# Replacing the weights' low halves by mismatch counts on VectorE, with a raw fp32 fallback product

A Trainium2 kernel in raw Bass, reviewed for correctness before it was run.

## The reference

~~~python
import numpy as np
import jax
import jax.numpy as jnp
def _softmax(x, axis=-1):
    return jax.nn.softmax(x, axis=axis)
def _gelu(x):
    return jax.nn.gelu(x, approximate=True)
def _silu(x):
    return jax.nn.silu(x)
def _sigmoid(x):
    return jax.nn.sigmoid(x)
def _layernorm(x, axis=-1, eps=1e-05):
    m = jnp.mean(x, axis=axis, keepdims=True)
    v = jnp.var(x, axis=axis, keepdims=True)
    return (x - m) / jnp.sqrt(v + eps)
def _scatter_add(tgt, idx, src, axis=0):
    return tgt.at[idx].add(src)
def _segment_sum(src, seg, n):
    return jax.ops.segment_sum(src, seg, n)
kernel_name = 'mk_sandwich_d1_jaxref_r8_614a85'
def setup_inputs(seed: int=0):
    np.random.seed(seed)
    _w = jnp.asarray
    def _L0_attn_setup():
        import jax, jax.numpy as jnp
        import numpy as np
        DIM = 128
        key = jax.random.key(seed)
        kx, kw = jax.random.split(key)
        x = jax.random.normal(kx, (4, 256, DIM), dtype=jnp.float32)
        W_qkv = jax.random.normal(kw, (3 * DIM, DIM), dtype=jnp.float32) * DIM ** (-0.5)
        return {'x': x, 'W_qkv': W_qkv}
    _L0_attn_in = _L0_attn_setup()
    def _L0_ffn_setup():
        import jax, jax.numpy as jnp
        import numpy as np
        D_IN, D_HID = (128, 512)
        def _ternary(key, shape):
            return jax.random.randint(key, shape, -1, 2).astype(jnp.float32)
        def _tlin(x, w, s):
            return jnp.einsum('bsi,oi->bso', x, w) * s
        key = jax.random.key(seed)
        ks = jax.random.split(key, 12)
        inv = lambda fan: 1.0 / np.sqrt(fan).astype(np.float32)
        return {'x': jax.random.normal(ks[0], (4, 256, D_IN), dtype=jnp.float32), 'w1_w': _ternary(ks[1], (D_HID, D_IN)), 'w1_s': jax.random.uniform(ks[2], (D_HID,), dtype=jnp.float32) * inv(D_IN), 'w2_w': _ternary(ks[3], (D_HID, D_IN)), 'w2_s': jax.random.uniform(ks[4], (D_HID,), dtype=jnp.float32) * inv(D_IN), 'h1_w': _ternary(ks[5], (D_HID, D_HID)), 'h1_s': jax.random.uniform(ks[6], (D_HID,), dtype=jnp.float32) * inv(D_HID), 'h2_w': _ternary(ks[7], (D_HID, D_HID)), 'h2_s': jax.random.uniform(ks[8], (D_HID,), dtype=jnp.float32) * inv(D_HID), 'w3_w': _ternary(ks[9], (D_IN, D_HID)), 'w3_s': jax.random.uniform(ks[10], (D_IN,), dtype=jnp.float32) * inv(D_HID)}
    _L0_ffn_in = _L0_ffn_setup()
    _d = {'L0_attn_x': _L0_attn_in['x'], 'L0_attn_W_qkv': _L0_attn_in['W_qkv'], 'L0_ffn_w1_w': _L0_ffn_in['w1_w'], 'L0_ffn_w1_s': _L0_ffn_in['w1_s'], 'L0_ffn_w2_w': _L0_ffn_in['w2_w'], 'L0_ffn_w2_s': _L0_ffn_in['w2_s'], 'L0_ffn_h1_w': _L0_ffn_in['h1_w'], 'L0_ffn_h1_s': _L0_ffn_in['h1_s'], 'L0_ffn_h2_w': _L0_ffn_in['h2_w'], 'L0_ffn_h2_s': _L0_ffn_in['h2_s'], 'L0_ffn_w3_w': _L0_ffn_in['w3_w'], 'L0_ffn_w3_s': _L0_ffn_in['w3_s']}
    _x0 = _d['L0_attn_x']
    _d['L0_attn_x'] = jax.random.normal(jax.random.fold_in(jax.random.key(seed), 1), (8, 256, 128), dtype=_x0.dtype)
    del _x0
    return _d
def reference(L0_attn_x, L0_attn_W_qkv, L0_ffn_w1_w, L0_ffn_w1_s, L0_ffn_w2_w, L0_ffn_w2_s, L0_ffn_h1_w, L0_ffn_h1_s, L0_ffn_h2_w, L0_ffn_h2_s, L0_ffn_w3_w, L0_ffn_w3_s):
    def _L0_attn_ref(x, W_qkv):
        import jax, jax.numpy as jnp
        import numpy as np
        DIM = 128
        qkv = jnp.einsum('bnd,ed->bne', x, W_qkv)
        B, N, _ = qkv.shape
        qkv = qkv.reshape(B, N, 3, DIM).transpose(2, 0, 1, 3)
        q, k, v = (qkv[0], qkv[1], qkv[2])
        scale = DIM ** (-0.5)
        attn = jnp.einsum('bnd,bmd->bnm', q * scale, k)
        attn = jax.nn.softmax(attn, axis=-1)
        out = jnp.einsum('bnm,bmd->bnd', attn, v)
        return out
    def _L0_ffn_ref(x, w1_w, w1_s, w2_w, w2_s, h1_w, h1_s, h2_w, h2_s, w3_w, w3_s):
        import jax, jax.numpy as jnp
        import numpy as np
        D_IN, D_HID = (128, 512)
        def _ternary(key, shape):
            return jax.random.randint(key, shape, -1, 2).astype(jnp.float32)
        def _tlin(x, w, s):
            return jnp.einsum('bsi,oi->bso', x, w) * s
        h = jax.nn.silu(_tlin(x, w1_w, w1_s)) * _tlin(x, w2_w, w2_s)
        h = jax.nn.gelu(_tlin(h, h1_w, h1_s), approximate=False)
        h = jax.nn.gelu(_tlin(h, h2_w, h2_s), approximate=False)
        return _tlin(h, w3_w, w3_s)
    x = L0_attn_x
    x = x + _layernorm(_L0_attn_ref(_layernorm(x, axis=-1), L0_attn_W_qkv), axis=-1)
    x = x + _layernorm(_L0_ffn_ref(_layernorm(x, axis=-1), L0_ffn_w1_w, L0_ffn_w1_s, L0_ffn_w2_w, L0_ffn_w2_s, L0_ffn_h1_w, L0_ffn_h1_s, L0_ffn_h2_w, L0_ffn_h2_s, L0_ffn_w3_w, L0_ffn_w3_s), axis=-1)
    return x
_drawn_inputs = setup_inputs
def setup_inputs(seed=0):
    import zlib
    import numpy as np
    out = dict(_drawn_inputs(seed))
    spreads = {}
    factors = {}
    for name, (base, spread) in spreads.items():
        noise = np.random.default_rng([zlib.crc32(name.encode()), seed]).standard_normal(out[name].shape)
        drawn = base * np.exp(spread * noise) if base else spread * noise
        out[name] = jnp.asarray(drawn.astype(out[name].dtype))
    for name, factor in factors.items():
        out[name] = (out[name] * factor).astype(out[name].dtype)
    return out
~~~

## The kernel before

This version passed the check below.

Parts that the change does not touch are left out, as marked.

~~~python
from contextlib import ExitStack
import numpy as np
import concourse.bass as bass
from concourse import mybir
P = 128
BATCHES, SEQ, D = 8, 256, 128
HID = 512
TILES = BATCHES * SEQ // P
TB = 4
TOK = TB * P
BLOCKS = TILES // TB
LAST = BLOCKS - 1
KT = HID // P
EPS = 1e-5
SCALE = float(D) ** -0.5
WARM = (8, 10, 6, 4, 4, 4, 12, 2)
S_W1, S_W2, S_H1, S_H2, S_W3 = 0, KT, 2 * KT, 3 * KT, 4 * KT
N_SCALES = 4 * KT + 1
def sandwich_kernel(nc, x, w_attn, w12, h1, h2, w3, scales, out):
    f32, f32r = mybir.dt.float32, mybir.dt.float32r
    ACT, ALU = mybir.ActivationFunctionType, mybir.AluOpType
    AX = mybir.AxisListType.X
# ... lines 23 to 25 left out
    with ctx:
        def sb(name, shape, dt=f32):
            return ctx.enter_context(nc.sbuf_tensor(name, shape, dt))
        def bank(name):
            return ctx.enter_context(nc.psum_tensor(name, [P, 512], f32))
        def sem(name):
            return ctx.enter_context(nc.semaphore(name))
        wa_raw = sb("wa_raw", [P, 3 * D])
        w12_raw = sb("w12_raw", [P, 2 * HID])
        h1_raw, h2_raw = sb("h1_raw", [P, KT, HID]), sb("h2_raw", [P, KT, HID])
        w3_raw = sb("w3_raw", [P, KT * D])
        sc = sb("sc", [P, N_SCALES])
        qk = sb("qk", [P, D])
        qk_hi, qk_lo = sb("qk_hi", [P, D], f32r), sb("qk_lo", [P, D], f32r)
        wv_hi, wv_lo = sb("wv_hi", [P, D], f32r), sb("wv_lo", [P, D], f32r)
        w12_hi, w12_lo = sb("w12_hi", [P, 2 * HID], f32r), sb("w12_lo", [P, 2 * HID], f32r)
        h1_hi, h1_lo = sb("h1_hi", [P, KT, HID], f32r), sb("h1_lo", [P, KT, HID], f32r)
        h2_hi, h2_lo = sb("h2_hi", [P, KT, HID], f32r), sb("h2_lo", [P, KT, HID], f32r)
        w3_hi, w3_lo = sb("w3_hi", [P, KT * D], f32r), sb("w3_lo", [P, KT * D], f32r)
        ident = sb("ident", [P, P])
        minus_half = sb("minus_half", [P, TB])
        ones = sb("ones", [P, 1])
        warm = sb("warm", [P, 512], mybir.dt.bfloat16)
        lo_abs = sb("lo_abs", [P, KT * HID])
        lo_sums = sb("lo_sums", [P, 4])
        flags = sb("flags", [1, 4])
        W12, H1, H2, W3 = range(4)
        FLAG_GROUPS = ((W12, H1 + 1), (H2, W3 + 1))
        POOL_A1, POOL_A2, POOL_A3 = 3, 3, 3
        xs = sb("xs", [P, TILES, D])
        x1 = sb("x1", [P, TILES, D])
        outs = sb("outs", [P, TILES, D])
        xn = sb("xn", [P, TB, D])
        xn2 = sb("xn2", [P, TB, D])
        probs = sb("probs", [P, TB, SEQ])
        y_n = sb("y_n", [P, TB, D])
        v_hi, v_lo = sb("v_hi", [P, TB, D], f32r), sb("v_lo", [P, TB, D], f32r)
# ... lines 63 to 83 left out
        F = [bank(f"F{i}") for i in range(4)]
        A = [bank(f"A{i}") for i in range(4)]
        x_loaded = [sem(f"x_loaded{b}") for b in range(BLOCKS)]
        wa_loaded, w12_loaded, sc_loaded = sem("wa_loaded"), sem("w12_loaded"), sem("sc_loaded")
        h1_loaded, h2_loaded, w3_loaded = sem("h1_loaded"), sem("h2_loaded"), sem("w3_loaded")
        warm_ready = sem("warm_ready")
        zeroed, ident_ready = sem("zeroed"), sem("ident_ready")
        qk_summed, qk_copied, qk_split, qk_ready = sem("qk_summed"), sem("qk_copied"), sem("qk_split"), sem("qk_ready")
        wv_split, wv_ready = sem("wv_split"), sem("wv_ready")
        w12_split, w12_ready = sem("w12_split"), sem("w12_ready")
        h1_split, h1_ready = sem("h1_split"), sem("h1_ready")
        h2_split, h2_ready = sem("h2_split"), sem("h2_ready")
        w3_split, w3_ready = sem("w3_split"), sem("w3_ready")
        lo_sums_ready, flags_in_psum, flags_ready = sem("lo_sums_ready"), sem("flags_in_psum"), sem("flags_ready")
        chain = sem("vector_chain")
        x1_shifted, y_centred = sem("x1_shifted"), sem("y_centred")
        var_ready = [sem(f"var_ready{i}") for i in range(4)]
        rstd_ready = [sem(f"rstd_ready{i}") for i in range(4)]
        xn_ready, xT_in_psum, xT_hi_ready, xT_ready = sem("xn_ready"), sem("xT_in_psum"), sem("xT_hi_ready"), sem("xT_ready")
        gT_in_psum, gT_hi_ready, gT_ready = sem("gT_in_psum"), sem("gT_hi_ready"), sem("gT_ready")
        v_in_psum, v_hi_ready, v_ready = sem("v_in_psum"), sem("v_hi_ready"), sem("v_ready")
        scores_ready, max_ready, probs_ready, sums_ready = sem("scores_ready"), sem("max_ready"), sem("probs_ready"), sem("sums_ready")
        pT_in_psum, pT_hi_ready, pT_ready = sem("pT_in_psum"), sem("pT_hi_ready"), sem("pT_ready")
# ... lines 107 to 116 left out
        y_shift_ready, yn_ready, out_ready, out_stored = sem("y_shift_ready"), sem("yn_ready"), sem("out_ready"), sem("out_stored")
        def on_pool(b, slices):
            return slices - (b == LAST)
        def a1_lo_done(b, o):
# ... lines 121 to 127 left out
        def _(sp):
# ... lines 129 to 133 left out
            load_x(1)
            sp.dma_start(w12_raw[:, :], w12).then_inc(w12_loaded, 16)
            sp.dma_start(sc[:, :], scales).then_inc(sc_loaded, 16)
            sp.dma_start(h1_raw[:, :, :], h1.rearrange("(k p) o -> p k o", p=P)).then_inc(h1_loaded, 16)
            load_x(2)
            sp.dma_start(h2_raw[:, :, :], h2.rearrange("(k p) o -> p k o", p=P)).then_inc(h2_loaded, 16)
            load_x(3)
            sp.dma_start(w3_raw[:, :], w3).then_inc(w3_loaded, 16)
            for b in range(LAST):
                sp.wait_ge(out_ready, b + 1)
# ... lines 144 to 147 left out
                sp.dma_start(out_view[:, 2 * LAST + g, :],
                             outs[:, TB * LAST + 2 * g:TB * LAST + 2 * g + 2, :].rearrange("p j d -> p (j d)")).then_inc(out_stored, 16)
            sp.wait_ge(out_stored, 16 * (BLOCKS + 1))
        @block.gpsimd
        def _(pool):
            nc.gpsimd.memset(warm[:, :], 0.0).then_inc(warm_ready, 1)
            nc.gpsimd.memset(ident[:, :], 0.0).then_inc(zeroed, 1)
            nc.gpsimd.memset(minus_half[:, :], -0.5).then_inc(zeroed, 1)
            nc.gpsimd.memset(ones[:, :], 1.0).then_inc(zeroed, 1)
            pool.wait_ge(zeroed, 3)
            nc.gpsimd.affine_select(out=ident[:, :], in_=ident[:, :], compare_op=ALU.not_equal, fill=1.0, base=0,
                                    pattern=[[-1, P]], channel_multiplier=1).then_inc(ident_ready, 1)
            def rsqrt(ln, b):
                pool.wait_ge(var_ready[ln], b + 1)
                nc.gpsimd.tensor_tensor(rstd[:, ln, :], ve[:, ln, :], minus_half[:, :], ALU.pow).then_inc(rstd_ready[ln], 1)
            def lo_part(b, o, dst, hi, hi_sem, full_sem, done):
                pool.wait_ge(hi_sem, KT * b + o + 1)
                pool.wait_ge(full_sem, KT * b + o + 1)
                nc.gpsimd.tensor_tensor(dst[:, o, :], act_full[:, o, :], hi[:, o, :].bitcast(f32), ALU.subtract).then_inc(done, 1)
            def last_add(b):
                pool.wait_ge(yn_ready, TB * (b + 1))
                pool.wait_ge(x1_ready, b + 1)
                nc.gpsimd.tensor_tensor(outs[:, TB * b:TB * (b + 1), :], y_n[:, :, :],
                                        x1[:, TB * b:TB * (b + 1), :], ALU.add).then_inc(out_ready, 1)
            def weights_lo(lo, raw, hi, split, n, done):
                pool.wait_ge(split, n)
                nc.gpsimd.tensor_tensor(lo, raw, hi.bitcast(f32), ALU.subtract).then_inc(done, 1)
            def h2_weights_lo(slices):
                for k in slices:
                    weights_lo(h2_lo[:, k, :], h2_raw[:, k, :], h2_hi[:, k, :], h2_split, k + 1, h2_ready)
            rsqrt(LN_X, 0)
            weights_lo(w12_lo[:, :], w12_raw[:, :], w12_hi[:, :], w12_split, 1, w12_ready)
            rsqrt(LN_X, 1)
            for k in range(KT):
                weights_lo(h1_lo[:, k, :], h1_raw[:, k, :], h1_hi[:, k, :], h1_split, k + 1, h1_ready)
            rsqrt(LN_O, 0)
            h2_weights_lo((0, 1))
            rsqrt(LN_X1, 0)
            h2_weights_lo((2, 3))
            weights_lo(w3_lo[:, :], w3_raw[:, :], w3_hi[:, :], w3_split, 1, w3_ready)
            for o in range(POOL_A1):
                lo_part(0, o, a1_lo, a1_hi, a1_hi_ready, a1_full, a1_lo_pool)
            rsqrt(LN_X, 2)
            for b in range(BLOCKS):
                if b > 0:
                    rsqrt(LN_Y, b - 1)
                for o in range(on_pool(b, POOL_A2)):
                    lo_part(b, o, a2_lo, a2_hi, a2_hi_ready, a2_full, a2_lo_pool)
                if b + 1 < BLOCKS:
# ... lines 197 to 208 left out
            for g in range(2):
                pool.wait_ge(var_ready[LN_Y], BLOCKS + g)
                nc.gpsimd.tensor_tensor(rstd[:, LN_Y, 2 * g:2 * g + 2], ve[:, LN_Y, 2 * g:2 * g + 2],
                                        minus_half[:, 0:2], ALU.pow).then_inc(rstd_ready[LN_Y], 1)
        @block.scalar
        def _(act):
            def hi_from_psum(dst, src, ready, n, done):
                act.wait_ge(ready, n)
                nc.scalar.activation(dst, src, ACT.Copy).then_inc(done, 1)
            def exps(b):
                for t in range(TB):
                    g, j = divmod(t, 2)
                    if j == 0:
                        act.wait_ge(max_ready, 2 * b + g + 1)
                    if b > 0 and t == 0:
                        act.wait_ge(pT_in_psum, 2 * b)
                        act.wait_ge(x1_ready, b)
                    nc.scalar.activation(probs[:, t, :], S_BANK[g][:, j * SEQ:(j + 1) * SEQ], ACT.Exp,
                                         bias=neg_max[:, t:t + 1], accum_out=sums[:, t:t + 1]).then_inc(probs_ready, 1)
            def front(b, part):
                if part == 0:
                    if b > 0:
                        act.wait_ge(scores_ready, 2 * b)
                    hi_from_psum(xT_hi[:, :], A[1][:, :], xT_in_psum, b + 1, xT_hi_ready)
                else:
                    hi_from_psum(gT_hi[:, :], A[1][:, :], gT_in_psum, b + 1, gT_hi_ready)
                    if b > 0:
                        act.wait_ge(oT_in_psum, b)
                    hi_from_psum(v_hi[:, :, :], A[2][:, :], v_in_psum, b + 1, v_hi_ready)
            def probs_hi(b):
                for g in range(2):
                    if b > 0 and g == 0:
                        act.wait_ge(oT_in_psum, b)
                    hi_from_psum(pT_hi[:, g, :], PT_BANK[g][:, :], pT_in_psum, 2 * b + g + 1, pT_hi_ready)
            def attention_T(b):
                act.wait_ge(oT_in_psum, b + 1)
                if b > 0:
                    act.wait_ge(o_in_psum, b)
                nc.scalar.activation(oT[:, :], A[0][:, :], ACT.Copy).then_inc(oT_ready, 1)
            def x2T(b):
                if b > 0:
                    act.wait_ge(up_in_psum, KT * b)
                hi_from_psum(x2T_hi[:, :], A[3][:, :], x2T_in_psum, b + 1, x2T_hi_ready)
            def silus(b, slices):
                for o in slices:
                    act.wait_ge(up_in_psum, KT * b + o + 1)
                    if KT * b + o >= 2:
                        act.wait_ge(a1_full, KT * b + o - 1)
                    nc.scalar.activation(silu1[:, o % 2, :], F[2 * (o % 2)][:, :], ACT.Silu,
                                         scale=sc[:, S_W1 + o:S_W1 + o + 1]).then_inc(silu_ready, 1)
            def gelu(b, o, first_scale, in_psum, slot_free, done):
                act.wait_ge(in_psum, KT * b + o + 1)
                act.wait_ge(*slot_free)
                nc.scalar.activation(act_full[:, o, :], F[o][:, :], ACT.Gelu,
                                     scale=sc[:, first_scale + o:first_scale + o + 1]).then_inc(done, 1)
            def gelu1(b, o):
                gelu(b, o, S_H1, h1_in_psum, a1_lo_done(b, o), a2_full)
            def gelu2(b, o):
                gelu(b, o, S_H2, h2_in_psum, a2_lo_done(b, o), a3_full)
            def scaled_yT(b):
                act.wait_ge(yT_in_psum, b + 1)
                if b > 0:
                    act.wait_ge(y_in_psum, b)
                nc.scalar.activation(yT[:, :], A[1][:, :], ACT.Copy, scale=sc[:, S_W3:S_W3 + 1]).then_inc(yT_ready, 1)
            def y_normalised(b):
                act.wait_ge(y_shift_ready, b + 1)
                if b > 0:
                    act.wait_ge(out_ready, b)
                for t in range(TB):
                    nc.scalar.activation(y_n[:, t, :], A[2][:, t * D:(t + 1) * D], ACT.Identity,
                                         bias=y_shift[:, t:t + 1], scale=rstd[:, LN_Y, t:t + 1]).then_inc(yn_ready, 1)
            def weights_hi(dst, raw, loaded, split):
                act.wait_ge(loaded, 16)
                nc.scalar.activation(dst, raw, ACT.Copy).then_inc(split, 1)
            def sum_of_lo(n, lo, ready, count):
                act.wait_ge(ready, count)
                if n > 0:
                    act.wait_ge(lo_sums_ready, n)
                nc.scalar.activation(lo_abs[:, 0:LO_COLUMNS[n]], lo, ACT.Abs,
                                     accum_out=lo_sums[:, n:n + 1]).then_inc(lo_sums_ready, 1)
            LO_COLUMNS = (2 * HID, KT * HID, KT * HID, KT * D)
            S_BANK = (A[3], A[0])
            PT_BANK = (A[3], A[1])
            act.wait_ge(qk_summed, 1)
            nc.scalar.activation(qk[:, :], F[0][:, 0:D], ACT.Copy, scale=SCALE).then_inc(qk_copied, 1)
            act.wait_ge(sc_loaded, 16)
            def h1_weights_hi(slices):
                for k in slices:
                    weights_hi(h1_hi[:, k, :], h1_raw[:, k, :], h1_loaded, h1_split)
            front(0, 0)
            weights_hi(w12_hi[:, :], w12_raw[:, :], w12_loaded, w12_split)
            front(0, 1)
            h1_weights_hi((0, 1))
            exps(0)
            probs_hi(0)
            h1_weights_hi((2,))
            attention_T(0)
            front(1, 0)
            h1_weights_hi((3,))
            sum_of_lo(W12, w12_lo[:, :], w12_ready, 1)
            for k in range(KT):
                weights_hi(h2_hi[:, k, :], h2_raw[:, k, :], h2_loaded, h2_split)
            front(1, 1)
            sum_of_lo(H1, h1_lo[:, :, :].rearrange("p k o -> p (k o)"), h1_ready, KT)
            weights_hi(w3_hi[:, :], w3_raw[:, :], w3_loaded, w3_split)
            x2T(0)
            silus(0, range(KT))
            sum_of_lo(H2, h2_lo[:, :, :].rearrange("p k o -> p (k o)"), h2_ready, KT)
            sum_of_lo(W3, w3_lo[:, :], w3_ready, 1)
            for b in range(BLOCKS):
                if b + 1 < BLOCKS:
                    exps(b + 1)
                    probs_hi(b + 1)
                gelu1(b, 0)
                gelu1(b, 1)
                if b + 1 < BLOCKS:
                    attention_T(b + 1)
                gelu1(b, 2)
# ... lines 327 to 347 left out
            for g in range(2):
                c = slice(g * SEQ, (g + 1) * SEQ)
                act.wait_ge(h2_in_psum, KT * BLOCKS + g)
                if g == 0:
                    act.wait_ge(*a2_lo_done(LAST, KT - 1))
                nc.scalar.activation(act_full[:, KT - 1, c], (F[3], A[3])[g][:, c], ACT.Gelu,
                                     scale=sc[:, S_H2 + KT - 1:S_H2 + KT]).then_inc(a3_full, 1)
            for g in range(2):
                c = slice(g * SEQ, (g + 1) * SEQ)
                act.wait_ge(yT_in_psum, BLOCKS + g)
                if g == 0:
                    act.wait_ge(y_in_psum, LAST)
                nc.scalar.activation(yT[:, c], A[(1, 0)[g]][:, c], ACT.Copy, scale=sc[:, S_W3:S_W3 + 1]).then_inc(yT_ready, 1)
        @block.vector
        def _(dve):
            links = [0]
            def link(ins):
                links[0] += 1
                ins.then_inc(chain, 1)
                dve.wait_ge(chain, links[0])
            def lo_part(dst, full, hi, hi_sem, n, done):
                dve.wait_ge(hi_sem, n)
                nc.vector.tensor_tensor(dst, full, hi.bitcast(f32), ALU.subtract).then_inc(done, 1)
            def statistics(ln, tiles):
                for t in range(TB):
# ... lines 373 to 377 left out
            def x_statistics(b):
                dve.wait_ge(x_loaded[b], 16)
                statistics(LN_X, lambda t: xs[:, TB * b + t, :])
                nc.vector.tensor_scalar(ve[:, LN_X, :], mv[:, LN_X, :, 1], EPS, None, ALU.add).then_inc(var_ready[LN_X], 1)
            def x_normalised(b):
                if b > 0:
                    dve.wait_ge(xT_in_psum, b)
                normalise(b, LN_X, lambda t: xs[:, TB * b + t, :], xn, xn_ready)
            def normalise(b, ln, src, dst, done):
                dve.wait_ge(rstd_ready[ln], b + 1)
                for t in range(TB):
                    nc.vector.tensor_scalar(dst[:, t, :], src(t), mv[:, ln, t, 0:1], rstd[:, ln, t:t + 1],
                                            ALU.subtract, ALU.mult).then_inc(done, 1)
            def maxima(b, batches):
                for g in batches:
                    s = (A[3], A[0])[g]
                    dve.wait_ge(scores_ready, 2 * b + g + 1)
                    if b > 0 and g == 0:
                        dve.wait_ge(probs_ready, TB * b)
                    nc.vector.tensor_reduce(neg_max[:, 2 * g:2 * g + 2], s[:, :].rearrange("p (j m) -> p j m", j=2),
                                            AX, ALU.max, negate=True).then_inc(max_ready, 1)
            def xT_part(b):
                lo_part(xT_lo[:, :], A[1][:, :], xT_hi[:, :], xT_hi_ready, b + 1, xT_ready)
# ... lines 401 to 403 left out
            def probs_lo(b):
                dve.wait_ge(probs_ready, TB * (b + 1))
                nc.vector.scalar_tensor_tensor(eps_s2[:, :], sums[:, :], EPS, sums[:, :], ALU.mult, ALU.mult).then_inc(sums_ready, 1)
                for g, s in enumerate((A[3], A[1])):
                    lo_part(pT_lo[:, g, :], s[:, :], pT_hi[:, g, :], pT_hi_ready, 2 * b + g + 1, pT_ready)
# ... lines 409 to 414 left out
            def x1_block(b):
                o = lambda t: A[3][:, t * D:(t + 1) * D]
                dve.wait_ge(rstd_ready[LN_O], b + 1)
                for t in range(TB):
                    last = nc.vector.scalar_tensor_tensor(x1[:, TB * b + t, :], o(t), rstd[:, LN_O, t:t + 1], xs[:, TB * b + t, :],
                                                          ALU.mult, ALU.add)
                last.then_inc(x1_ready, 1)
                nc.vector.tensor_tensor(o_shift[:, TB * b:TB * (b + 1)], mv[:, LN_O, :, 0], rstd[:, LN_O, :], ALU.mult)
                dve.wait_ge(x1_ready, b + 1)
                x1t = lambda t: x1[:, TB * b + t, :]
                statistics(LN_X1, x1t)
                nc.vector.tensor_scalar(ve[:, LN_X1, :], mv[:, LN_X1, :, 1], EPS, None, ALU.add).then_inc(var_ready[LN_X1], 1)
            def x1_normalised(b):
                if b > 0:
                    dve.wait_ge(x2T_in_psum, b)
                normalise(b, LN_X1, lambda t: x1[:, TB * b + t, :], xn2, xn2_ready)
            def x2T_part(b):
                lo_part(x2T_lo[:, :], A[3][:, :], x2T_hi[:, :], x2T_hi_ready, b + 1, x2T_ready)
            def gated(b, o):
                dve.wait_ge(silu_ready, KT * b + o + 1)
                if b > 0:
                    dve.wait_ge(*a3_lo_done(b - 1, o))
                nc.vector.scalar_tensor_tensor(act_full[:, o, :], F[2 * (o % 2) + 1][:, :], sc[:, S_W2 + o:S_W2 + o + 1],
                                               silu1[:, o % 2, :], ALU.mult, ALU.mult).then_inc(a1_full, 1)
                act_hi(b, o, a1_hi, a1_full, a1_hi_ready, h1_in_psum, KT * b)
            def act_hi(b, o, hi, full_sem, hi_sem, used_sem, used):
                if b > 0 and o == 0:
                    dve.wait_ge(used_sem, used)
                dve.wait_ge(full_sem, KT * b + o + 1)
                nc.vector.tensor_copy(hi[:, o, :], act_full[:, o, :]).then_inc(hi_sem, 1)
            def a2_parts(b, o):
                act_hi(b, o, a2_hi, a2_full, a2_hi_ready, h2_in_psum, KT * b)
# ... lines 447 to 452 left out
            def last_a3_parts(g):
                o, c, n = KT - 1, slice(g * SEQ, (g + 1) * SEQ), KT * BLOCKS + g
                dve.wait_ge(a3_full, n)
                nc.vector.tensor_copy(a3_hi[:, o, c], act_full[:, o, c]).then_inc(a3_hi_ready, 1)
                lo_part(a3_lo[:, o, c], act_full[:, o, c], a3_hi[:, o, c], a3_hi_ready, n, a3_lo_dve)
            def act_lo(b, o, dst, hi, hi_sem, full_sem, done):
                dve.wait_ge(full_sem, KT * b + o + 1)
                lo_part(dst[:, o, :], act_full[:, o, :], hi[:, o, :], hi_sem, KT * b + o + 1, done)
            def gates(b, slices):
                for o in slices:
                    gated(b, o)
# ... lines 464 to 466 left out
            def y_statistics(b):
                dve.wait_ge(y_in_psum, b + 1)
                if b > 0:
                    dve.wait_ge(yn_ready, TB * b)
                statistics(LN_Y, lambda t: A[2][:, t * D:(t + 1) * D])
                nc.vector.tensor_scalar(ve[:, LN_Y, :], mv[:, LN_Y, :, 1], EPS, None, ALU.add).then_inc(var_ready[LN_Y], 1)
            def y_shifts(b):
                dve.wait_ge(rstd_ready[LN_Y], b + 1)
                link(nc.vector.tensor_tensor(y_shift[:, :], mv[:, LN_Y, :, 0], rstd[:, LN_Y, :], ALU.mult))
                nc.vector.scalar_tensor_tensor(y_shift[:, :], y_shift[:, :], -1.0, o_shift[:, TB * b:TB * (b + 1)],
                                               ALU.mult, ALU.subtract).then_inc(y_shift_ready, 1)
            def shift_x1(b):
                for t in range(TB):
                    nc.vector.tensor_scalar(x1[:, TB * b + t, :], x1[:, TB * b + t, :], o_shift[:, TB * b + t:TB * b + t + 1],
                                            None, ALU.subtract).then_inc(x1_shifted, 1)
            def last_statistics(g):
                y = lambda t: (A[2], F[0])[g][:, t * D:(t + 1) * D]
                tiles = (2 * g, 2 * g + 1)
                dve.wait_ge(y_in_psum, BLOCKS + g)
                for t in tiles:
                    last = nc.vector.bn_stats(stats[:, LN_Y, t, :], y(t))
# ... lines 488 to 491 left out
                c = slice(2 * g, 2 * g + 2)
                nc.vector.tensor_scalar(ve[:, LN_Y, c], mv[:, LN_Y, c, 1], EPS, None, ALU.add).then_inc(var_ready[LN_Y], 1)
            def last_centred(g):
                y = lambda t: (A[2], F[0])[g][:, t * D:(t + 1) * D]
                for t in (2 * g, 2 * g + 1):
                    last = nc.vector.tensor_scalar(outs[:, TB * LAST + t, :], y(t), mv[:, LN_Y, t, 0:1], None, ALU.subtract)
                last.then_inc(y_centred, 1)
            def last_out(g):
                dve.wait_ge(rstd_ready[LN_Y], BLOCKS + g)
                dve.wait_ge(y_centred, g + 1)
                dve.wait_ge(x1_shifted, TB)
                for t in (2 * g, 2 * g + 1):
                    last = nc.vector.scalar_tensor_tensor(outs[:, TB * LAST + t, :], outs[:, TB * LAST + t, :], rstd[:, LN_Y, t:t + 1],
                                                          x1[:, TB * LAST + t, :], ALU.mult, ALU.add)
                last.then_inc(out_ready, 1)
            def copy_flags(group, source):
                dve.wait_ge(flags_in_psum, group + 1)
                c = slice(*FLAG_GROUPS[group])
                nc.vector.tensor_copy(flags[0:1, c], source[0:1, c]).then_inc(flags_ready, 1)
            x_statistics(0)
            dve.wait_ge(wa_loaded, 16)
            nc.vector.tensor_copy(wv_hi[:, :], wa_raw[:, 2 * D:3 * D]).then_inc(wv_split, 1)
            lo_part(wv_lo[:, :], wa_raw[:, 2 * D:3 * D], wv_hi[:, :], wv_split, 1, wv_ready)
            x_normalised(0)
            dve.wait_ge(qk_copied, 1)
            nc.vector.tensor_copy(qk_hi[:, :], qk[:, :]).then_inc(qk_split, 1)
            lo_part(qk_lo[:, :], qk[:, :], qk_hi[:, :], qk_split, 1, qk_ready)
            xT_part(0)
            x_statistics(1)
            gv_part(0)
            maxima(0, (0, 1))
            probs_lo(0)
            x_normalised(1)
            attention_out(0)
            xT_part(1)
            x1_block(0)
            gv_part(1)
            x1_normalised(0)
            copy_flags(0, F[0])
            x2T_part(0)
            gates(0, (0, 1))
            gates(0, (2, 3))
            maxima(1, (0, 1))
            x_statistics(2)
            for b in range(BLOCKS):
                if b > 0:
                    y_statistics(b - 1)
                if b + 1 < BLOCKS:
                    probs_lo(b + 1)
                if b > 0:
                    y_shifts(b - 1)
                if b == LAST:
                    shift_x1(b)
# ... lines 545 to 586 left out
        def _(pe):
            def product(out, terms):
                last = None
                for n, (w_hi, w_lo, x_hi, x_lo) in enumerate(terms):
# ... lines 591 to 593 left out
            def ffn_product(n, groups, hi_ready=None, lo_ready=None):
                last_slice = len(groups[0][1]) - 1
                for k in range(last_slice + 1):
                    if hi_ready:
                        pe.wait_ge(*hi_ready(k))
                    for out, terms in groups:
                        nc.tensor.matmul(out, terms[k][0], terms[k][2], start=(k == 0), stop=False)
                with pe.If(flag[n] != 0):
                    for out, terms in groups:
                        for _, w_lo, x_hi, _ in terms:
                            nc.tensor.matmul(out, w_lo, x_hi, start=False, stop=False)
                last = []
                for i, (out, terms) in enumerate(groups):
                    for k, (w_hi, _, _, x_lo) in enumerate(terms):
                        if lo_ready and i == 0:
                            pe.wait_ge(*lo_ready(k))
                        mm = nc.tensor.matmul(out, w_hi, x_lo, start=False, stop=(k == last_slice))
                    last.append(mm)
                return last
            def sum_flags(group, out):
                pe.wait_ge(lo_sums_ready, FLAG_GROUPS[group][1])
                c = slice(*FLAG_GROUPS[group])
                nc.tensor.matmul(out[0:1, c], ones[:, :], lo_sums[:, c], start=True, stop=True).then_inc(flags_in_psum, 1)
            def read_flag(n):
                pe.wait_ge(flags_ready, (1, 1, 2, 2)[n])
                flag[n] = pe.value_load(flags[0:1, n:n + 1].bitcast(mybir.dt.int32))
            flag = {}
            def front_transposes(b):
                if b > 0:
                    pe.wait_ge(pT_ready, 2 * b)
                for t in range(TB):
                    pe.wait_ge(xn_ready, TB * b + t + 1)
# ... lines 626 to 682 left out
                last.then_inc(x2T_in_psum, 1)
            def up(b, slices):
                pe.wait_ge(x2T_ready, b + 1)
                for o in slices:
                    if o >= 2:
                        pe.wait_ge(a1_full, KT * b + o - 1)
                    elif b > 0:
                        pe.wait_ge(a3_full, KT * (b - 1) + 2 * o + 2)
                    columns = [slice(m * HID + o * P, m * HID + (o + 1) * P) for m in range(2)]
                    ffn_product(W12, [(F[2 * (o % 2) + m][:, :], [(w12_hi[:, c], w12_lo[:, c], x2T_hi[:, :], x2T_lo[:, :])])
                                      for m, c in enumerate(columns)])[-1].then_inc(up_in_psum, 1)
            def hidden(b, slices, flag_n, w_hi, w_lo, x_hi, x_lo, bank_free, hi_sem, lo_done, done):
                groups = []
                for o in slices:
                    pe.wait_ge(*bank_free(o))
                    c = slice(o * P, (o + 1) * P)
                    groups.append((F[o][:, :], [(w_hi[:, k, c], w_lo[:, k, c], x_hi[:, k, :], x_lo[:, k, :]) for k in range(KT)]))
                first = slices[0] == 0
                for last in ffn_product(flag_n, groups, (lambda k: (hi_sem, KT * b + k + 1)) if first else None,
                                        (lambda k: lo_done(b, k)) if first else None):
                    last.then_inc(done, 1)
            def down(b):
                pe.wait_ge(gT_ready, min(b + 3, BLOCKS))
                ffn_product(W3, [(A[1][:, :], [(w3_hi[:, k * D:(k + 1) * D], w3_lo[:, k * D:(k + 1) * D], a3_hi[:, k, :], a3_lo[:, k, :])
                                               for k in range(KT)])],
                            lambda k: (a3_hi_ready, KT * b + k + 1), lambda k: a3_lo_done(b, k))[0].then_inc(yT_in_psum, 1)
            def last_h2_slice(g):
                c, o = slice(g * SEQ, (g + 1) * SEQ), slice((KT - 1) * P, KT * P)
                pe.wait_ge(a2_full, KT * BLOCKS)
                ffn_product(H2, [((F[3], A[3])[g][:, c], [(h2_hi[:, k, o], h2_lo[:, k, o], a2_hi[:, k, c], a2_lo[:, k, c])
                                                    for k in range(KT)])])[0].then_inc(h2_in_psum, 1)
            def last_down(g):
                c = slice(g * SEQ, (g + 1) * SEQ)
                ffn_product(W3, [(A[(1, 0)[g]][:, c], [(w3_hi[:, k * D:(k + 1) * D], w3_lo[:, k * D:(k + 1) * D],
                                                        a3_hi[:, k, c], a3_lo[:, k, c]) for k in range(KT)])],
                            lambda k: (a3_hi_ready, KT * LAST + k + 1 + (g if k == KT - 1 else 0)),
                            lambda k: (a3_lo_dve, a3_lo_done(LAST, k)[1] + g) if k == KT - 1 else a3_lo_done(LAST, k),
                            )[0].then_inc(yT_in_psum, 1)
            def last_y_transposes(g):
                pe.wait_ge(yT_ready, BLOCKS + g)
                for t in (2 * g, 2 * g + 1):
                    last = nc.tensor.transpose((A[2], F[0])[g][:, t * P:(t + 1) * P], yT[:, t * P:(t + 1) * P], ident[:, :])
                last.then_inc(y_in_psum, 1)
            def y_transposes(b):
                pe.wait_ge(yT_ready, b + 1)
                pe.wait_ge(v_ready, min(b + 3, BLOCKS))
                for t in range(TB):
                    last = nc.tensor.transpose(A[2][:, t * P:(t + 1) * P], yT[:, t * P:(t + 1) * P], ident[:, :])
                last.then_inc(y_in_psum, 1)
            def h1_layer(b, slices):
                hidden(b, slices, H1, h1_hi, h1_lo, a1_hi, a1_lo, lambda o: (a1_full, KT * b + 3 + o // 2),
                       a1_hi_ready, a1_lo_done, h1_in_psum)
            def h2_layer(b, slices):
                hidden(b, slices, H2, h2_hi, h2_lo, a2_hi, a2_lo, lambda o: (a2_full, KT * b + o + 1),
                       a2_hi_ready, a2_lo_done, h2_in_psum)
            def keep_warm(n):
                for _ in range(n):
                    nc.tensor.matmul(F[3][:, :], warm[:, 0:P], warm[:, :], start=True, stop=True)
            pe.wait_ge(warm_ready, 1)
            keep_warm(WARM[0])
            pe.wait_ge(wa_loaded, 16)
            nc.tensor.matmul(F[0][:, 0:D], wa_raw[:, 0:D], wa_raw[:, D:2 * D], start=True, stop=True).then_inc(qk_summed, 1)
            pe.wait_ge(ident_ready, 1)
            keep_warm(WARM[1])
# ... lines 747 to 813 left out
def kernel(**inputs):
# ... lines 815 to 829 left out
    args = [nc.dram_tensor(name, v.shape, mybir.dt.from_np(v.dtype), kind="ExternalInput").ap() for name, v in arrays.items()]
    out = nc.dram_tensor("out", (BATCHES, SEQ, D), mybir.dt.float32, kind="ExternalOutput").ap()
# ... lines 832 to 835 left out
~~~

## The change

The feed-forward weights are normally exact in f32r, so the kernel stops computing and storing a low half for each one. VectorE instead compares each raw weight slice with its rounded copy and accumulates the number of differing elements into `counts`. TensorE sums those counts over the partitions, and VectorE's reduction of the result is the flag for each matrix. Where a flag is set, the guarded branch restarts the accumulation with raw fp32 weights against `x_hi`, which frees GpSimd and ScalarE work as well as SBUF.

~~~diff
--- before.py
+++ after.py
@@ -37,21 +37,20 @@
         sc = sb("sc", [P, N_SCALES])
         qk = sb("qk", [P, D])
         qk_hi, qk_lo = sb("qk_hi", [P, D], f32r), sb("qk_lo", [P, D], f32r)
         wv_hi, wv_lo = sb("wv_hi", [P, D], f32r), sb("wv_lo", [P, D], f32r)
-        w12_hi, w12_lo = sb("w12_hi", [P, 2 * HID], f32r), sb("w12_lo", [P, 2 * HID], f32r)
-        h1_hi, h1_lo = sb("h1_hi", [P, KT, HID], f32r), sb("h1_lo", [P, KT, HID], f32r)
-        h2_hi, h2_lo = sb("h2_hi", [P, KT, HID], f32r), sb("h2_lo", [P, KT, HID], f32r)
-        w3_hi, w3_lo = sb("w3_hi", [P, KT * D], f32r), sb("w3_lo", [P, KT * D], f32r)
+        w12_hi = sb("w12_hi", [P, 2 * HID], f32r)
+        h1_hi, h2_hi = sb("h1_hi", [P, KT, HID], f32r), sb("h2_hi", [P, KT, HID], f32r)
+        w3_hi = sb("w3_hi", [P, KT * D], f32r)
         ident = sb("ident", [P, P])
         minus_half = sb("minus_half", [P, TB])
         ones = sb("ones", [P, 1])
         warm = sb("warm", [P, 512], mybir.dt.bfloat16)
-        lo_abs = sb("lo_abs", [P, KT * HID])
-        lo_sums = sb("lo_sums", [P, 4])
+        differs = sb("differs", [P, HID])
+        counts = sb("counts", [P, 4, KT])
         flags = sb("flags", [1, 4])
         W12, H1, H2, W3 = range(4)
-        FLAG_GROUPS = ((W12, H1 + 1), (H2, W3 + 1))
+        COUNTED = (2, 2 + KT, 2 + 2 * KT, 3 + 2 * KT)
         POOL_A1, POOL_A2, POOL_A3 = 3, 3, 3
         xs = sb("xs", [P, TILES, D])
         x1 = sb("x1", [P, TILES, D])
         outs = sb("outs", [P, TILES, D])
@@ -89,13 +88,11 @@
         warm_ready = sem("warm_ready")
         zeroed, ident_ready = sem("zeroed"), sem("ident_ready")
         qk_summed, qk_copied, qk_split, qk_ready = sem("qk_summed"), sem("qk_copied"), sem("qk_split"), sem("qk_ready")
         wv_split, wv_ready = sem("wv_split"), sem("wv_ready")
-        w12_split, w12_ready = sem("w12_split"), sem("w12_ready")
-        h1_split, h1_ready = sem("h1_split"), sem("h1_ready")
-        h2_split, h2_ready = sem("h2_split"), sem("h2_ready")
-        w3_split, w3_ready = sem("w3_split"), sem("w3_ready")
-        lo_sums_ready, flags_in_psum, flags_ready = sem("lo_sums_ready"), sem("flags_in_psum"), sem("flags_ready")
+        w12_split, h1_split, h2_split, w3_split = sem("w12_split"), sem("h1_split"), sem("h2_split"), sem("w3_split")
+        counts_zeroed, counted = sem("counts_zeroed"), sem("counted")
+        flags_in_psum, flags_ready = sem("flags_in_psum"), sem("flags_ready")
         chain = sem("vector_chain")
         x1_shifted, y_centred = sem("x1_shifted"), sem("y_centred")
         var_ready = [sem(f"var_ready{i}") for i in range(4)]
         rstd_ready = [sem(f"rstd_ready{i}") for i in range(4)]
@@ -153,8 +150,9 @@
             nc.gpsimd.memset(warm[:, :], 0.0).then_inc(warm_ready, 1)
             nc.gpsimd.memset(ident[:, :], 0.0).then_inc(zeroed, 1)
             nc.gpsimd.memset(minus_half[:, :], -0.5).then_inc(zeroed, 1)
             nc.gpsimd.memset(ones[:, :], 1.0).then_inc(zeroed, 1)
+            nc.gpsimd.memset(counts[:, :, :], 0.0).then_inc(counts_zeroed, 1)
             pool.wait_ge(zeroed, 3)
             nc.gpsimd.affine_select(out=ident[:, :], in_=ident[:, :], compare_op=ALU.not_equal, fill=1.0, base=0,
                                     pattern=[[-1, P]], channel_multiplier=1).then_inc(ident_ready, 1)
             def rsqrt(ln, b):
@@ -168,24 +166,12 @@
                 pool.wait_ge(yn_ready, TB * (b + 1))
                 pool.wait_ge(x1_ready, b + 1)
                 nc.gpsimd.tensor_tensor(outs[:, TB * b:TB * (b + 1), :], y_n[:, :, :],
                                         x1[:, TB * b:TB * (b + 1), :], ALU.add).then_inc(out_ready, 1)
-            def weights_lo(lo, raw, hi, split, n, done):
-                pool.wait_ge(split, n)
-                nc.gpsimd.tensor_tensor(lo, raw, hi.bitcast(f32), ALU.subtract).then_inc(done, 1)
-            def h2_weights_lo(slices):
-                for k in slices:
-                    weights_lo(h2_lo[:, k, :], h2_raw[:, k, :], h2_hi[:, k, :], h2_split, k + 1, h2_ready)
             rsqrt(LN_X, 0)
-            weights_lo(w12_lo[:, :], w12_raw[:, :], w12_hi[:, :], w12_split, 1, w12_ready)
             rsqrt(LN_X, 1)
-            for k in range(KT):
-                weights_lo(h1_lo[:, k, :], h1_raw[:, k, :], h1_hi[:, k, :], h1_split, k + 1, h1_ready)
             rsqrt(LN_O, 0)
-            h2_weights_lo((0, 1))
             rsqrt(LN_X1, 0)
-            h2_weights_lo((2, 3))
-            weights_lo(w3_lo[:, :], w3_raw[:, :], w3_hi[:, :], w3_split, 1, w3_ready)
             for o in range(POOL_A1):
                 lo_part(0, o, a1_lo, a1_hi, a1_hi_ready, a1_full, a1_lo_pool)
             rsqrt(LN_X, 2)
             for b in range(BLOCKS):
@@ -279,15 +265,8 @@
                                          bias=y_shift[:, t:t + 1], scale=rstd[:, LN_Y, t:t + 1]).then_inc(yn_ready, 1)
             def weights_hi(dst, raw, loaded, split):
                 act.wait_ge(loaded, 16)
                 nc.scalar.activation(dst, raw, ACT.Copy).then_inc(split, 1)
-            def sum_of_lo(n, lo, ready, count):
-                act.wait_ge(ready, count)
-                if n > 0:
-                    act.wait_ge(lo_sums_ready, n)
-                nc.scalar.activation(lo_abs[:, 0:LO_COLUMNS[n]], lo, ACT.Abs,
-                                     accum_out=lo_sums[:, n:n + 1]).then_inc(lo_sums_ready, 1)
-            LO_COLUMNS = (2 * HID, KT * HID, KT * HID, KT * D)
             S_BANK = (A[3], A[0])
             PT_BANK = (A[3], A[1])
             act.wait_ge(qk_summed, 1)
             nc.scalar.activation(qk[:, :], F[0][:, 0:D], ACT.Copy, scale=SCALE).then_inc(qk_copied, 1)
@@ -304,18 +283,14 @@
             h1_weights_hi((2,))
             attention_T(0)
             front(1, 0)
             h1_weights_hi((3,))
-            sum_of_lo(W12, w12_lo[:, :], w12_ready, 1)
             for k in range(KT):
                 weights_hi(h2_hi[:, k, :], h2_raw[:, k, :], h2_loaded, h2_split)
             front(1, 1)
-            sum_of_lo(H1, h1_lo[:, :, :].rearrange("p k o -> p (k o)"), h1_ready, KT)
             weights_hi(w3_hi[:, :], w3_raw[:, :], w3_loaded, w3_split)
             x2T(0)
             silus(0, range(KT))
-            sum_of_lo(H2, h2_lo[:, :, :].rearrange("p k o -> p (k o)"), h2_ready, KT)
-            sum_of_lo(W3, w3_lo[:, :], w3_ready, 1)
             for b in range(BLOCKS):
                 if b + 1 < BLOCKS:
                     exps(b + 1)
                     probs_hi(b + 1)
@@ -503,12 +478,26 @@
                 for t in (2 * g, 2 * g + 1):
                     last = nc.vector.scalar_tensor_tensor(outs[:, TB * LAST + t, :], outs[:, TB * LAST + t, :], rstd[:, LN_Y, t:t + 1],
                                                           x1[:, TB * LAST + t, :], ALU.mult, ALU.add)
                 last.then_inc(out_ready, 1)
+            def count_rounded(n, column, raw, hi, split, count):
+                dve.wait_ge(split, count)
+                nc.vector.scalar_tensor_tensor(differs[:, :], raw, 1.0, hi.bitcast(f32), ALU.mult, ALU.not_equal,
+                                               accum_out=counts[:, n, column:column + 1]).then_inc(counted, 1)
+            def count_w12():
+                for m in range(2):
+                    c = slice(m * HID, (m + 1) * HID)
+                    count_rounded(W12, m, w12_raw[:, c], w12_hi[:, c], w12_split, 1)
+            def count_h1(slices):
+                for k in slices:
+                    count_rounded(H1, k, h1_raw[:, k, :], h1_hi[:, k, :], h1_split, k + 1)
+            def count_h2(slices):
+                for k in slices:
+                    count_rounded(H2, k, h2_raw[:, k, :], h2_hi[:, k, :], h2_split, k + 1)
             def copy_flags(group, source):
                 dve.wait_ge(flags_in_psum, group + 1)
-                c = slice(*FLAG_GROUPS[group])
-                nc.vector.tensor_copy(flags[0:1, c], source[0:1, c]).then_inc(flags_ready, 1)
+                nc.vector.tensor_reduce(flags[0:1, 2 * group:2 * group + 2], source[0:1, 0:2 * KT].rearrange("p (n k) -> p n k", n=2),
+                                        AX, ALU.add).then_inc(flags_ready, 1)
             x_statistics(0)
             dve.wait_ge(wa_loaded, 16)
             nc.vector.tensor_copy(wv_hi[:, :], wa_raw[:, 2 * D:3 * D]).then_inc(wv_split, 1)
             lo_part(wv_lo[:, :], wa_raw[:, 2 * D:3 * D], wv_hi[:, :], wv_split, 1, wv_ready)
@@ -519,20 +508,27 @@
             xT_part(0)
             x_statistics(1)
             gv_part(0)
             maxima(0, (0, 1))
+            dve.wait_ge(counts_zeroed, 1)
+            count_w12()
             probs_lo(0)
             x_normalised(1)
+            count_h1((0, 1))
             attention_out(0)
             xT_part(1)
+            count_h1((2,))
             x1_block(0)
             gv_part(1)
             x1_normalised(0)
+            count_h1((3,))
             copy_flags(0, F[0])
             x2T_part(0)
             gates(0, (0, 1))
             gates(0, (2, 3))
             maxima(1, (0, 1))
+            count_h2(range(KT))
+            count_rounded(W3, 0, w3_raw[:, :], w3_hi[:, :], w3_split, 1)
             x_statistics(2)
             for b in range(BLOCKS):
                 if b > 0:
                     y_statistics(b - 1)
@@ -599,10 +595,10 @@
                     for out, terms in groups:
                         nc.tensor.matmul(out, terms[k][0], terms[k][2], start=(k == 0), stop=False)
                 with pe.If(flag[n] != 0):
                     for out, terms in groups:
-                        for _, w_lo, x_hi, _ in terms:
-                            nc.tensor.matmul(out, w_lo, x_hi, start=False, stop=False)
+                        for k, (_, w_raw, x_hi, _) in enumerate(terms):
+                            nc.tensor.matmul(out, w_raw, x_hi.bitcast(f32), start=(k == 0), stop=False, skip_group_check=True)
                 last = []
                 for i, (out, terms) in enumerate(groups):
                     for k, (w_hi, _, _, x_lo) in enumerate(terms):
                         if lo_ready and i == 0:
@@ -610,11 +606,13 @@
                         mm = nc.tensor.matmul(out, w_hi, x_lo, start=False, stop=(k == last_slice))
                     last.append(mm)
                 return last
             def sum_flags(group, out):
-                pe.wait_ge(lo_sums_ready, FLAG_GROUPS[group][1])
-                c = slice(*FLAG_GROUPS[group])
-                nc.tensor.matmul(out[0:1, c], ones[:, :], lo_sums[:, c], start=True, stop=True).then_inc(flags_in_psum, 1)
+                pe.wait_ge(counted, COUNTED[2 * group + 1])
+                if group == 0:
+                    pe.wait_ge(zeroed, 3)
+                nc.tensor.matmul(out[0:1, 0:2 * KT], ones[:, :], counts[:, 2 * group:2 * group + 2, :].rearrange("p n k -> p (n k)"),
+                                 start=True, stop=True).then_inc(flags_in_psum, 1)
             def read_flag(n):
                 pe.wait_ge(flags_ready, (1, 1, 2, 2)[n])
                 flag[n] = pe.value_load(flags[0:1, n:n + 1].bitcast(mybir.dt.int32))
             flag = {}
@@ -688,33 +686,33 @@
                         pe.wait_ge(a1_full, KT * b + o - 1)
                     elif b > 0:
                         pe.wait_ge(a3_full, KT * (b - 1) + 2 * o + 2)
                     columns = [slice(m * HID + o * P, m * HID + (o + 1) * P) for m in range(2)]
-                    ffn_product(W12, [(F[2 * (o % 2) + m][:, :], [(w12_hi[:, c], w12_lo[:, c], x2T_hi[:, :], x2T_lo[:, :])])
+                    ffn_product(W12, [(F[2 * (o % 2) + m][:, :], [(w12_hi[:, c], w12_raw[:, c], x2T_hi[:, :], x2T_lo[:, :])])
                                       for m, c in enumerate(columns)])[-1].then_inc(up_in_psum, 1)
-            def hidden(b, slices, flag_n, w_hi, w_lo, x_hi, x_lo, bank_free, hi_sem, lo_done, done):
+            def hidden(b, slices, flag_n, w_hi, w_raw, x_hi, x_lo, bank_free, hi_sem, lo_done, done):
                 groups = []
                 for o in slices:
                     pe.wait_ge(*bank_free(o))
                     c = slice(o * P, (o + 1) * P)
-                    groups.append((F[o][:, :], [(w_hi[:, k, c], w_lo[:, k, c], x_hi[:, k, :], x_lo[:, k, :]) for k in range(KT)]))
+                    groups.append((F[o][:, :], [(w_hi[:, k, c], w_raw[:, k, c], x_hi[:, k, :], x_lo[:, k, :]) for k in range(KT)]))
                 first = slices[0] == 0
                 for last in ffn_product(flag_n, groups, (lambda k: (hi_sem, KT * b + k + 1)) if first else None,
                                         (lambda k: lo_done(b, k)) if first else None):
                     last.then_inc(done, 1)
             def down(b):
                 pe.wait_ge(gT_ready, min(b + 3, BLOCKS))
-                ffn_product(W3, [(A[1][:, :], [(w3_hi[:, k * D:(k + 1) * D], w3_lo[:, k * D:(k + 1) * D], a3_hi[:, k, :], a3_lo[:, k, :])
+                ffn_product(W3, [(A[1][:, :], [(w3_hi[:, k * D:(k + 1) * D], w3_raw[:, k * D:(k + 1) * D], a3_hi[:, k, :], a3_lo[:, k, :])
                                                for k in range(KT)])],
                             lambda k: (a3_hi_ready, KT * b + k + 1), lambda k: a3_lo_done(b, k))[0].then_inc(yT_in_psum, 1)
             def last_h2_slice(g):
                 c, o = slice(g * SEQ, (g + 1) * SEQ), slice((KT - 1) * P, KT * P)
                 pe.wait_ge(a2_full, KT * BLOCKS)
-                ffn_product(H2, [((F[3], A[3])[g][:, c], [(h2_hi[:, k, o], h2_lo[:, k, o], a2_hi[:, k, c], a2_lo[:, k, c])
+                ffn_product(H2, [((F[3], A[3])[g][:, c], [(h2_hi[:, k, o], h2_raw[:, k, o], a2_hi[:, k, c], a2_lo[:, k, c])
                                                     for k in range(KT)])])[0].then_inc(h2_in_psum, 1)
             def last_down(g):
                 c = slice(g * SEQ, (g + 1) * SEQ)
-                ffn_product(W3, [(A[(1, 0)[g]][:, c], [(w3_hi[:, k * D:(k + 1) * D], w3_lo[:, k * D:(k + 1) * D],
+                ffn_product(W3, [(A[(1, 0)[g]][:, c], [(w3_hi[:, k * D:(k + 1) * D], w3_raw[:, k * D:(k + 1) * D],
                                                         a3_hi[:, k, c], a3_lo[:, k, c]) for k in range(KT)])],
                             lambda k: (a3_hi_ready, KT * LAST + k + 1 + (g if k == KT - 1 else 0)),
                             lambda k: (a3_lo_dve, a3_lo_done(LAST, k)[1] + g) if k == KT - 1 else a3_lo_done(LAST, k),
                             )[0].then_inc(yT_in_psum, 1)
@@ -729,12 +727,12 @@
                 for t in range(TB):
                     last = nc.tensor.transpose(A[2][:, t * P:(t + 1) * P], yT[:, t * P:(t + 1) * P], ident[:, :])
                 last.then_inc(y_in_psum, 1)
             def h1_layer(b, slices):
-                hidden(b, slices, H1, h1_hi, h1_lo, a1_hi, a1_lo, lambda o: (a1_full, KT * b + 3 + o // 2),
+                hidden(b, slices, H1, h1_hi, h1_raw, a1_hi, a1_lo, lambda o: (a1_full, KT * b + 3 + o // 2),
                        a1_hi_ready, a1_lo_done, h1_in_psum)
             def h2_layer(b, slices):
-                hidden(b, slices, H2, h2_hi, h2_lo, a2_hi, a2_lo, lambda o: (a2_full, KT * b + o + 1),
+                hidden(b, slices, H2, h2_hi, h2_raw, a2_hi, a2_lo, lambda o: (a2_full, KT * b + o + 1),
                        a2_hi_ready, a2_lo_done, h2_in_psum)
             def keep_warm(n):
                 for _ in range(n):
                     nc.tensor.matmul(F[3][:, :], warm[:, 0:P], warm[:, :], start=True, stop=True)
~~~

## The check

The check is the build for the chip, then a run in the instruction-level simulator with its race detector on. The run must end, and the outputs must be finite and agree with the reference within bounds. The ways it can end:

A. it passes
B. a data race: two accesses to the same memory (SBUF, PSUM or DRAM) that nothing orders, a PSUM bank conflict among them
C. a semaphore race: a wait that different increments can meet, or an increment or clear that is not ordered with a wait and can change what the wait sees
D. deadlock or hang: instructions wait on each other for ever, whether the build finds the cycle, the simulator stops, or the run times out
E. NaN or inf turns up in an output or on the way
F. wrong values: finite, but they differ from the reference by more than the check allows
G. a read of memory that was never written or still holds another tile's data, or an access out of bounds
H. the build refuses the kernel: no space, an operand or instruction that the hardware rules do not allow, or a check of the builder such as low-precision accumulation
I. the chip stops the program with an error

## The review, before the run

**`differs`, least trusted.** All eleven `count_rounded` calls write the full `differs[:, :]`. The only wait is `dve.wait_ge(split, count)`, a ScalarE semaphore that says nothing about the previous VectorE write.
- `count_w12` issues two writes back to back under the same already met `w12_split >= 1`.
- `count_h1((0, 1))` and `count_h2(range(KT))` do the same. The W3 count then follows with only `w3_split`.
- `counted` is incremented each time, but VectorE never waits on it.

Nobody reads `differs`, so the values cannot suffer. A detector that orders same-engine accesses only through semaphores would still see unordered write-after-write.

The removed routine had this shape on ScalarE and guarded it: `if n > 0: act.wait_ge(lo_sums_ready, n)`. That wait served only the reuse of `lo_abs`. The other visible VectorE reuses are ordered by `link`, a done semaphore or a round trip. The repeated `keep_warm` writes are on TensorE and show nothing about VectorE.

**`counts`.** GpSimd zeroes it and increments `counts_zeroed`; VectorE waits for 1 before its first count. Each call has its own column. TensorE waits on `counted`, so the memset is ordered transitively, unused columns included. Group 0 reads columns 0:8 of the 16 and VectorE's later counts write 8:16, which is disjoint.

**Increments.** W12 gives 2, H1 4, H2 4 and W3 1, so the running totals are 2, 6, 10, 11. `COUNTED` matches, and `sum_flags` waits for 6 and 11. One engine makes all the increments, in order.

**`ones`.** The old order through GpSimd's low parts is gone. `pe.wait_ge(zeroed, 3)` replaces it.

**Raw and high weights on TensorE.** `counted` follows VectorE's waits on `w12_split`, all four `h1_split`, all four `h2_split` and `w3_split`. ScalarE raised those after the loads. Both operand sets are therefore ordered before use.

**Deadlock, group 0.** VectorE reaches `count_h1((3,))` after `attention_out(0)`, `gv_part(1)` and `x1_normalised(0)`. The old `lo_sums_ready >= 2` already required ScalarE's `front(1, 1)`. That needs TensorE's block-1 products, which need `xT_part(1)`, later in VectorE order than `attention_out(0)`. `sum_flags(0)` must therefore already sit after everything VectorE needs.

**Deadlock, group 1.** The eleventh count follows `maxima(1, (0, 1))`, so it needs `scores_ready` 3 and 4. The left-out TensorE schedule must issue those scores before `sum_flags(1)`. That is likely but not visible.

**PSUM flags.** The product now writes `out[0:1, 0:2 * KT]`, eight columns instead of two. `copy_flags` reads them after `flags_in_psum`, and `read_flag` waits for `flags_ready` before the flagged products.

**Shapes and values.** Every counted operand is [128, 512], including `w3_raw`. The reduction goes from [1, 2, 4] to [1, 2]. Ternary weights equal their f32r copies, so the sums are 0.0, whose int32 bits are zero. A spurious flag would still give raw × `x_hi` plus `w_hi` × `x_lo`.

**Restarted group.** `start=(k == 0)` in the branch discards the first sum. The Trainium skill's PSUM page says `first_mm` clears the written bits of the whole bank over the quadrants written. Each group in `groups` has a bank to itself, so no neighbouring group is lost. `skip_group_check=True` covers the second start in an open group.

**Build.** `accum_out` on `scalar_tensor_tensor` with `ALU.not_equal` has no precedent in the visible code. The fp32 product with 512 columns fits one bank.

Chances: A 0.39, B 0.47, C 0.01, D 0.04, E 0.01, F 0.02, G 0.01, H 0.05, I 0.00.

Forecast: B.

## The result

The version failed with a data race.

~~~text
RaceCondition: Single-core race (core 0)
WRITE(differs) without proper synchronization with prior op WRITE(differs) which is DVE instruction #32, but this WRITE is only synchronized with DVE instructions through #28.
Prior Instruction I-580 : DVE TensorScalarPtr wait:S[w12_split]>=1 out=[dt.float32@differs_set:[[512, 128], [1, 512]], dt.float32@counts_set:[[16, 128], [1, 1]]] in=[dt.float32@w12_raw_set:[[1024, 128], [1, 512]], 1, dt.float32@w12_hi_set:[[1024, 128], [1, 512]]] op0=AluOpType.mult reverse0=False op1=AluOpType.not_equal reverse1=False apply_transpose=False is_tensor_scalar_addr=False is_scalar_tensor_tensor=True is_tensor_tensor_scan=False negate_second_output=False  update:S[counted]++1
Current Instruction I-582 : DVE TensorScalarPtr wait:S[w12_split]>=1 out=[dt.float32@differs_set:[[512, 128], [1, 512]], dt.float32@counts_set+1:[[16, 128], [1, 1]]] in=[dt.float32@w12_raw_set+512:[[1024, 128], [1, 512]], 1, dt.float32@w12_hi_set+512:[[1024, 128], [1, 512]]] op0=AluOpType.mult reverse0=False op1=AluOpType.not_equal reverse1=False apply_transpose=False is_tensor_scalar_addr=False is_scalar_tensor_tensor=True is_tensor_tensor_scan=False negate_second_output=False  update:S[counted]++1
~~~

## The repair

A later version passed the same check. Against the failing version:

~~~diff
--- before.py
+++ after.py
@@ -43,19 +43,19 @@
         w3_hi = sb("w3_hi", [P, KT * D], f32r)
         ident = sb("ident", [P, P])
         minus_half = sb("minus_half", [P, TB])
         ones = sb("ones", [P, 1])
         warm = sb("warm", [P, 512], mybir.dt.bfloat16)
         differs = sb("differs", [P, HID])
         counts = sb("counts", [P, 4, KT])
         flags = sb("flags", [1, 4])
         W12, H1, H2, W3 = range(4)
-        COUNTED = (2, 2 + KT, 2 + 2 * KT, 3 + 2 * KT)
+        COUNTED_BEFORE = (0, 2, 2 + KT, 2 + 2 * KT, 3 + 2 * KT)
         POOL_A1, POOL_A2, POOL_A3 = 3, 3, 3
         xs = sb("xs", [P, TILES, D])
         x1 = sb("x1", [P, TILES, D])
         outs = sb("outs", [P, TILES, D])
         xn = sb("xn", [P, TB, D])
         xn2 = sb("xn2", [P, TB, D])
         probs = sb("probs", [P, TB, SEQ])
         y_n = sb("y_n", [P, TB, D])
         v_hi, v_lo = sb("v_hi", [P, TB, D], f32r), sb("v_lo", [P, TB, D], f32r)
@@ -475,18 +475,20 @@
                 dve.wait_ge(rstd_ready[LN_Y], BLOCKS + g)
                 dve.wait_ge(y_centred, g + 1)
                 dve.wait_ge(x1_shifted, TB)
                 for t in (2 * g, 2 * g + 1):
                     last = nc.vector.scalar_tensor_tensor(outs[:, TB * LAST + t, :], outs[:, TB * LAST + t, :], rstd[:, LN_Y, t:t + 1],
                                                           x1[:, TB * LAST + t, :], ALU.mult, ALU.add)
                 last.then_inc(out_ready, 1)
             def count_rounded(n, column, raw, hi, split, count):
                 dve.wait_ge(split, count)
+                if COUNTED_BEFORE[n] + column > 0:
+                    dve.wait_ge(counted, COUNTED_BEFORE[n] + column)
                 nc.vector.scalar_tensor_tensor(differs[:, :], raw, 1.0, hi.bitcast(f32), ALU.mult, ALU.not_equal,
                                                accum_out=counts[:, n, column:column + 1]).then_inc(counted, 1)
             def count_w12():
                 for m in range(2):
                     c = slice(m * HID, (m + 1) * HID)
                     count_rounded(W12, m, w12_raw[:, c], w12_hi[:, c], w12_split, 1)
             def count_h1(slices):
                 for k in slices:
                     count_rounded(H1, k, h1_raw[:, k, :], h1_hi[:, k, :], h1_split, k + 1)
@@ -601,19 +603,19 @@
                 last = []
                 for i, (out, terms) in enumerate(groups):
                     for k, (w_hi, _, _, x_lo) in enumerate(terms):
                         if lo_ready and i == 0:
                             pe.wait_ge(*lo_ready(k))
                         mm = nc.tensor.matmul(out, w_hi, x_lo, start=False, stop=(k == last_slice))
                     last.append(mm)
                 return last
             def sum_flags(group, out):
-                pe.wait_ge(counted, COUNTED[2 * group + 1])
+                pe.wait_ge(counted, COUNTED_BEFORE[2 * group + 2])
                 if group == 0:
                     pe.wait_ge(zeroed, 3)
                 nc.tensor.matmul(out[0:1, 0:2 * KT], ones[:, :], counts[:, 2 * group:2 * group + 2, :].rearrange("p n k -> p (n k)"),
                                  start=True, stop=True).then_inc(flags_in_psum, 1)
             def read_flag(n):
                 pe.wait_ge(flags_ready, (1, 1, 2, 2)[n])
                 flag[n] = pe.value_load(flags[0:1, n:n + 1].bitcast(mybir.dt.int32))
             flag = {}
             def front_transposes(b):
~~~

## Which parts matter

Each of these was run through the same check:

- the repair without its part at lines 484 to 484 (from `nc.vector.scalar_tensor_tensor(differs[:, :], raw, 1.0, hi.bitcast(f32`) of the failing version: failed with a data race, as before

## Why

**The fault.** `count_rounded` writes its element-wise result into one scratch tile, `differs[:, :]`, on every call. Before the write it waits only with `dve.wait_ge(split, count)`. That semaphore is raised by ScalarE when a rounded weight slice, or for W12 and W3 the whole matrix, is done. It says nothing about whether VectorE's previous write to `differs` has finished.

**How the message arises.** `count_w12` loops over `m` in `range(2)`, and both trips wait for `w12_split` to reach 1. In the message, I-580 reads `w12_raw_set` at offset 0 and accumulates into `counts_set` at offset 0, which is `m = 0`. I-582 reads `w12_raw_set+512` and accumulates into `counts_set+1`, which is `m = 1`. Both list `differs_set:[[512, 128], [1, 512]]` as an output, so the two writes cover exactly the same bytes.

I-580 raises `counted`, but I-582 does not wait for it. Its wait is `w12_split>=1`, which I-580's own wait had already required. The detector therefore credits I-582 with VectorE instructions only through #28, while the earlier write is #32. Program order on the one engine was not taken as ordering.

The two accumulator outputs are different columns of `counts`, and the message reports the conflict on `differs` alone.

**The repair.** The effective lines are `if COUNTED_BEFORE[n] + column > 0:` and `dve.wait_ge(counted, COUNTED_BEFORE[n] + column)`. `COUNTED_BEFORE` is (0, 2, 6, 10, 11) with `KT` = 4. The wait value is then the number of counts issued before:
- W12: 0 (no wait), 1.
- H1: 2, 3, 4, 5.
- H2: 6, 7, 8, 9.
- W3: 10.

The calls run in that order, so each count waits for the completion of all earlier ones. Each value can be met, because every awaited increment comes from an instruction ahead of the waiter in VectorE's own order.

The run of parts decides the matter: with the repair's part in front of `nc.vector.scalar_tensor_tensor(differs[:, :]` taken out, the check failed with a data race as before.

The rest of the repair adds no ordering of its own. `COUNTED` becomes `COUNTED_BEFORE` with a leading 0, and `sum_flags` indexes it with `2 * group + 2`. Its waits stay at 6 and 11, so this only makes one table serve both uses.

**Cure or silence.** The wait makes a real ordering between the writes. No value depended on it, though: no shown line reads `differs`, and the result used later is in the separate columns of `counts`. The repair makes the program satisfy the detector's rule and does not rescue a wrong number.

**What is not settled.** The run stopped at the first pair. The back-to-back calls inside `count_h1((0, 1))` and `count_h2(range(KT))`, and the W3 count after them, have the same form, but no run shows them reported. Pairs with other work between them, such as the last W12 count and the first H1 count, may have been ordered by round trips through other engines. Which wait gave the credit through #28 is not visible. Giving each call its own scratch tile would also remove the overlap (not run).

## On a chip

No harm is to be expected on a chip: in the code shown `differs` is written and never read, so the order of its writes changes no result, and the accumulated counts go to separate columns. This rests on the code. The Trainium skill's page on VectorE reports stale reads for a same-engine read after a write without a semaphore, but gives no measurement for two writes like these.

## The review in hindsight

The review had the right place, mechanism and letter. The step that decided it was to list every writer of `differs`, then ask what its one wait, `dve.wait_ge(split, count)`, proves. It answered that a ScalarE semaphore "says nothing about the previous VectorE write", and picked out `count_w12`, where both writes go "under the same already met `w12_split >= 1`". That is the pair in the message.

The strongest support was the precedent in the removed code: `act.wait_ge(lo_sums_ready, n)` in `sum_of_lo` guarded the reuse of `lo_abs` on ScalarE. The change again used one shared scratch tile, `differs`, now written by VectorE, but without such a wait. The review also set aside the `keep_warm` writes, which are on another engine, as evidence for neither side.

It correctly separated the race from wrong values by noting that nobody reads `differs`. Its arithmetic on `counted`, with waits at 6 and 11, agrees with the repair, which leaves both values unchanged. No real flaw shows in its reading of the race. Its doubt about building `accum_out` with `ALU.not_equal` is closed by the run, since that instruction reached the simulator.

## What to carry to other kernels

When a reduction moves to another engine, check its throw-away full-size output as well as its accumulator column: under this check a scratch tile written twice off TensorE needs an ordering even if nobody reads it. Ask of each wait which engine raises its semaphore, because a wait on another engine's split proves nothing by itself about the previous write on this engine. When a routine is deleted, look at each wait in it and find which line of the new code takes over its duty. In this check, program order on VectorE alone did not order two writes to the same bytes.
